# A change to a kernel

A Trainium2 kernel in raw Bass. Each change is traced through the code before it is run; then its result is given, and at the end why.

## The inputs

From the reference program:

~~~python
kernel_name = 'mk_decoder_postln_d1_seqx_r4_9ea57d'
~~~

The reference program's inputs, by name, type and shape:

~~~text
x: float32 [8, 256, 512]
ctx_2048: float32 [8, 256, 512]
mask_BxS2_ik0: int32 [8, 256]
L0_attn_W_Q: float32 [16, 512, 128]
L0_attn_W_K: float32 [16, 512, 128]
L0_attn_W_V: float32 [16, 512, 128]
L0_attn_W_O: float32 [16, 128, 512]
L0_attn_b_Q: float32 [16, 128]
L0_attn_b_K: float32 [16, 128]
L0_attn_b_V: float32 [16, 128]
L0_attn_b_O: float32 [512]
L0_xattn_Wq: float32 [512, 512]
L0_xattn_bq: float32 [512]
L0_xattn_Wk: float32 [512, 512]
L0_xattn_bk: float32 [512]
L0_xattn_Wv: float32 [512, 512]
L0_xattn_bv: float32 [512]
L0_xattn_Wo: float32 [512, 512]
L0_xattn_bo: float32 [512]
L0_xattn_ln_gamma: float32 [512]
L0_xattn_ln_beta: float32 [512]
L0_xattn_residual_scale: float32 []
L0_ffn_w1: float32 [2048, 512]
L0_ffn_b1: float32 [2048]
L0_ffn_gamma: float32 [2048]
L0_ffn_beta: float32 [2048]
L0_ffn_w2: float32 [512, 2048]
L0_ffn_b2: float32 [512]
~~~

## The kernel

This version passes the check below. Parts that the changes do not touch are left out, as marked.

~~~python
from contextlib import ExitStack
import concourse.bass as bass
from concourse import mybir
F32 = mybir.dt.float32
F32R = mybir.dt.float32r
BF16 = mybir.dt.bfloat16
I32 = mybir.dt.int32
ALU = mybir.AluOpType
ACT = mybir.ActivationFunctionType
AX_X = mybir.AxisListType.X
P = 128
def decoder_layer(nc, T, out):
    B, S, D = T["x"].shape
    HEADS = T["w_self"].shape[0] * 2
    GROUPS = HEADS // 2
    TILES = B * S // P
    PAIRS = B // 2
    CH = D // P
# ... lines 19 to 23 left out
    XD = D // XH
    CROSS_SCALE = 1.0 / float(XD) ** 0.5
    F = T["w1"].shape[2]
    FCH = F // P
    LN_EPS = 1e-5
    ROUND = 1.5 * 2.0 ** 23
    ctx = ExitStack()
    with ctx:
        def sem(name):
            return ctx.enter_context(nc.semaphore(name))
        def keep(name, shape, dt=F32):
            return ctx.enter_context(nc.sbuf_tensor(name, shape, dt))
        acc = keep("acc", [P, TILES, D])
        ident = keep("ident", [P, P])
# ... lines 38 to 43 left out
        psum = ctx.enter_context(nc.psum_tensor("psum", [P, 8 * 512], F32))
        bank = [psum[:, i * 512:(i + 1) * 512] for i in range(8)]
        xmax = keep("xmax", [P, TILES])
        recips = keep("recips", [P, TILES, 6], BF16)
        bias_rows = keep("bias_rows", [6, F], BF16)
# ... lines 49 to 90 left out
def self_attention(nc, T, env, keep):
    (acc, ident, bank, const_in, acc_in, o_added, UNITS, CH, D, W, S, LW, PAIRS, GROUPS, TILES,
     SELF_SCALE) = (env[n] for n in (
         "acc ident bank const_in acc_in o_added UNITS CH D W S LW PAIRS GROUPS TILES SELF_SCALE").split())
    F, recips, bias_rows = (env[n] for n in "F recips bias_rows".split())
# ... lines 96 to 100 left out
    psQ, psK, psV, psO, psS0, psS1, psT, psZ = bank
    psS = (psS0, psS1)
    with ExitStack() as ctx:
        def sem(name):
            return keep.enter_context(nc.semaphore(name))
        def sb(name, shape, dt=F32):
            return ctx.enter_context(nc.sbuf_tensor(name, shape, dt))
# ... lines 108 to 132 left out
        xT_in = [sem(f"xT_in{i}") for i in range(PAIRS)]
# ... lines 134 to 164 left out
        b1 = sb("b1", [P, 3, F // P])
        b1_parts = sb("b1_parts", [P, 3, F // P], BF16)
        def live(t, lag):
            return not isinstance(t, int) or 0 <= t - lag < UNITS
# ... lines 169 to 184 left out
        def o_bank(m):
            return psQ if isinstance(m, int) and m >= 2 * UNITS - 8 and m % 2 == 1 else psO
        def o_live(t, k):
            return live(t, 4) if k % 2 == 0 else live(t, 5)
        def sync(sp):
            xT = T["xT"]
            stages = [(stage[:, n % STG, :], T["w_self"][0, n], stage_in[n % STG]) for n in range(PIECES)]
            windows = [(acc[:, 4 * w:4 * w + 4, :], xT[:, :, w * W:(w + 1) * W], xT_in[w]) for w in range(PAIRS)]
            consts = [(dst[:], src, const_in) for dst, src in (
                (qk_bias, T["qk_bias"]), (cos, T["cos"]), (sin, T["sin"]), (tri, T["tri"]),
                (ident, T["ident"]), (v_bias, T["v_bias"].partition_broadcast(P)))]
# ... lines 196 to 205 left out
            pieces = nc.dram_tensor("b1_pieces", [3, F], BF16, kind="Internal").ap()
# ... lines 207 to 211 left out
            sp.dma_start(acc[:], T["x"].rearrange("b (j p) d -> p (b j) d", p=P)).then_inc(acc_in, 16)
# ... lines 213 to 216 left out
        def tensor(pe):
            def three(ps, pairs):
                last = None
                for n, (ah, al, bh, bl) in enumerate(pairs):
                    pe.matmul(ps, ah, bh, start=n == 0, stop=False)
                    pe.matmul(ps, ah, bl, start=False, stop=False)
                    last = pe.matmul(ps, al, bh, start=False, stop=n == len(pairs) - 1)
                return last
# ... lines 225 to 236 left out
            def project_v(t, k):
# ... lines 238 to 241 left out
                for j in range(2):
# ... lines 243 to 245 left out
                    last = three(psV[:, j * 256:(j + 1) * 256],
                                 [(x_hi[:, c, tok], x_lo[:, c, tok], wv[c][0], wv[c][1]) for c in range(CH)])
                last.then_inc(v_proj, 1)
# ... lines 249 to 257 left out
            def turn(u, b):
# ... lines 259 to 262 left out
                for n in range(3):
                    last = pe.transpose(psT[:, n * P:(n + 1) * P], p[:, b, n * P:(n + 1) * P], ident[:])
                last.then_inc(turned, 1)
            def mix(u, k, b):
# ... lines 267 to 274 left out
                last = pe.matmul(psZ[:, o + P:o + S], v[:, w % 2, 2 * b + 1, h * P:(h + 1) * P],
                                 pT[:, b, S:LW], start=False, stop=True)
                if b == 1:
                    last.then_inc(z_mm, 1)
# ... lines 279 to 320 left out
        def vector(dve):
            def split_x(w):
                for c in range(CH):
                    dve.wait_ge(x_rounded, w * CH + c + 1)
                    tok = slice(w * W, (w + 1) * W)
                    nc.vector.tensor_tensor(x_lo[:, c, tok], acc[:, w * CH + c, :], x_hi[:, c, tok].bitcast(F32),
                                            ALU.subtract).then_inc(x_split, 1)
            def split_bias():
# ... lines 329 to 331 left out
                nc.vector.tensor_tensor(b1[:, 1, :], b1[:, 0, :], b1_parts[:, 0, :], ALU.subtract).then_inc(b1_split, 1)
# ... lines 333 to 335 left out
                nc.vector.tensor_tensor(b1[:, 2, :], b1[:, 1, :], b1_parts[:, 1, :], ALU.subtract).then_inc(b1_split, 1)
# ... lines 337 to 341 left out
            def mask_and_max(u, b):
                dve.wait_ge(scores, u * 2 + b + 1)
                wait(dve, abs_ready, (u - 1) * 2 + b + 1)
                nc.vector.scalar_tensor_tensor(s[:, b, :], psS[b][:, 0:LW], SELF_SCALE, tri[:],
                                               ALU.mult, ALU.mult).then_inc(s_ready, 1)
# ... lines 347 to 352 left out
            def rope(t, k, which, g2):
# ... lines 354 to 356 left out
                bias = qk_bias[:, which, g2]
                for o, i, tab, dst in ((slice(0, P), slice(0, P), cos, rope_a),
# ... lines 359 to 361 left out
                    last = nc.vector.scalar_tensor_tensor(
                        dst[o, which, :].rearrange("p (b s) -> p b s", b=2),
                        ps[i, :].rearrange("p (b s) -> p b s", b=2), bias[i],
                        tab[i, :].unsqueeze(1).broadcast_to([n, 2, S]), ALU.add, ALU.mult)
                last.then_inc(qk_turned, 1)
            def times_sign(u, b):
                dve.wait_ge(e_ready, u * 2 + b + 1)
                wait(dve, turned, (u - 1) * 2 + b + 1)
                nc.vector.tensor_tensor(p[:, b, :], e[:, b, :], sgn[:, b, :], ALU.mult).then_inc(p_ready, 1)
            def invert(u, b):
                dve.wait_ge(total_ready, u * 2 + b + 1)
                nc.vector.tensor_scalar(total_e[:, b, :], total[:, b, :], 1e-6, None, ALU.add
# ... lines 374 to 377 left out
            def v_out(u, k, vb):
# ... lines 379 to 381 left out
                nc.vector.tensor_tensor(v[:, w % 2, 2 * h:2 * h + 2, :],
                                        psV[:, :].rearrange("p (j n) -> p j n", j=2),
                                        vb.unsqueeze(1).broadcast_to([P, 2, 256]), ALU.add
                                        ).then_inc(v_ready, 1)
            def z_low(u, k):
# ... lines 387 to 390 left out
                nc.vector.tensor_tensor(z_lo[:, w % 2, h, :], psZ[:, :], z_hi[:, w % 2, h, :].bitcast(F32),
                                        ALU.subtract).then_inc(z_ready, 1)
            def add_output(t, k, j):
# ... lines 394 to 398 left out
                tile = acc[:, 4 * w + first + j, :]
                nc.vector.tensor_tensor(tile, o_bank(n + j)[:, :], tile, ALU.add).then_inc(o_added, 1)
# ... lines 401 to 430 left out
        def scalar(act):
            def round_x(w):
                act.wait_ge(xT_in[w], 16)
                for c in range(CH):
                    nc.scalar.copy(x_hi[:, c, w * W:(w + 1) * W], acc[:, w * CH + c, :]).then_inc(x_rounded, 1)
# ... lines 436 to 441 left out
            def exps(u, b):
                act.wait_ge(max_ready, u * 2 + b + 1)
                act.wait_ge(abs_ready, u * 2 + b + 1)
                nc.scalar.activation(e[:, b, 0:P], e[:, b, 0:P], ACT.Exp, bias=neg_max[:, b, 0:1])
                nc.scalar.activation(e[:, b, P:LW], e[:, b, P:LW], ACT.Exp, bias=neg_max[:, b, 1:2]
# ... lines 447 to 453 left out
            def take_turned(u, b):
                act.wait_ge(turned, u * 2 + b + 1)
                wait(act, z_mm, u)
                nc.scalar.copy(pT[:, b, :], psT[:, 0:LW]).then_inc(pT_ready, 1)
# ... lines 458 to 482 left out
            round_x(0)
            for n in range(STG):
                round_piece(0, n)
            round_x(1)
            for n in range(STG, PIECES):
                round_piece(0, n)
            def emit(t, k, i):
# ... lines 490 to 506 left out
                if isinstance(t, int) and t + 2 < PAIRS:
                    round_x(t + 2)
            slots(act, emit)
        def gpsimd(pool):
            def split_low(n, g_done):
                pool.wait_ge(w_rounded, g_done + (n + 1))
                nc.gpsimd.tensor_tensor(w_lo[:, n, :], stage[:, n % STG, :], w_hi[:, n, :].bitcast(F32),
                                        ALU.subtract).then_inc(w_ready, 1)
            def add_rope(t, k, which):
                pool.wait_ge(qk_turned, t * 2 + which + 1)
                wait(pool, scores, (t - 2) * 2 + 2)
                nc.gpsimd.tensor_tensor(qk[:, k % 2, which, :], rope_a[:, which, :], rope_b[:, which, :],
                                        ALU.add).then_inc(qk_ready, 1)
            def norm(u, b):
                pool.wait_ge(inv_ready, u * 2 + b + 1)
                for rows, cols in ((0, slice(0, P)), (1, slice(P, LW))):
                    n = cols.stop - cols.start
                    last = nc.gpsimd.tensor_tensor(p[:, b, cols], p[:, b, cols],
                                                   inv[:, b, rows:rows + 1].broadcast_to([P, n]), ALU.mult)
                last.then_inc(p_normed, 1)
# ... lines 527 to 536 left out
            def emit(t, k, i):
# ... lines 538 to 546 left out
                elif live(t, 0):
# ... lines 548 to 556 left out
def cross_attention(nc, T, env, keep):
    (acc, ident, bank, o_added, x2_ready, B, CH, D, S, TILES, CROSS_SCALE, LN_EPS, UNITS) = (env[n] for n in (
        "acc ident bank o_added x2_ready B CH D S TILES CROSS_SCALE LN_EPS UNITS").split())
# ... lines 560 to 563 left out
    H = P // HEADS_IN
    ATTEND_DONE = TILES * 8
    psS, psA, psP, psO = bank[0:4], bank[4], (bank[5], bank[6]), bank[7]
    LIMIT = 50.0
    v_proj = env["shared_sems"]["v_proj"]
    with ExitStack() as ctx:
        def sem(name):
            return keep.enter_context(nc.semaphore(name))
        def sb(name, shape, dt=F32):
            return ctx.enter_context(nc.sbuf_tensor(name, shape, dt))
# ... lines 574 to 577 left out
        x1 = sb("x1", [P, 2, D])
# ... lines 579 to 582 left out
        b_o = sb("b_o", [P, D])
        vb = sb("vb", [P, D])
        ob = sb("ob", [P, D])
# ... lines 586 to 589 left out
        y = sb("y", [P, 2, D])
        qT = sb("qT", [P, 2, CH, S])
        kT = sb("kT", [P, 2, CH, S])
        v = sb("xv", [P, 2, 2, D])
# ... lines 594 to 600 left out
        gamma = sb("gamma", [P, D])
        beta = sb("beta", [P, D])
# ... lines 603 to 667 left out
        def live(b, back=0):
            return not isinstance(b, int) or 0 <= b - back < B
# ... lines 670 to 693 left out
        def tensor(pe):
            def three(ps, pairs):
                for n, (ah, al, bh, bl) in enumerate(pairs):
                    pe.matmul(ps, ah, bh, start=n == 0, stop=False)
                    pe.matmul(ps, ah, bl, start=False, stop=False)
                    last = pe.matmul(ps, al, bh, start=False, stop=n == len(pairs) - 1)
                return last
# ... lines 701 to 703 left out
            def project_k(b, o):
# ... lines 705 to 710 left out
                elif o == 1:
                    wait(pe, kq_out, b * 8)
                elif o == 2:
# ... lines 714 to 725 left out
            def turn_x(b, j):
                pe.wait_ge(x1_ready, b * 2 + j + 1)
                if j == 0:
                    pe.wait_ge(kq_out, b * 8 + 4)
                else:
                    pe.wait_ge(v_out, b * 2 + 2)
                for c in range(CH):
                    last = pe.transpose(psP[j][:, c * P:(c + 1) * P],
                                        x1[:, j, c * P:(c + 1) * P], ident[:])
                last.then_inc(t_mm, 1)
            def project_q(b, o):
# ... lines 737 to 740 left out
                elif o >= 2:
# ... lines 742 to 747 left out
            def score(b, par, c):
# ... lines 749 to 752 left out
                for kt in range(2):
                    for h in range(HEADS_IN):
                        rows = slice(h * H, (h + 1) * H)
                        last = pe.matmul(psS[h][:, kt * S:(kt + 1) * S], kT[rows, par, c, kt * P:(kt + 1) * P],
                                         qT[rows, par, c, :], start=True, stop=True)
                last.then_inc(s_mm, 1)
            def mix(b, par, c):
# ... lines 760 to 769 left out
                for h in range(HEADS_IN):
                    last = pe.matmul(psA[h * H:(h + 1) * H, S:2 * S], ones[:], e_sum[:, h, :], start=True, stop=True,
                                     tile_position=(0, h * H))
                last.then_inc(av_mm, 1)
            def output(b, par, j):
# ... lines 775 to 784 left out
                three((psP[1] if final else psO)[:, :], [(o_hi[:, par, c, tok], o_lo[:, par, c, tok], w_hi[:, O_ + c, :], w_lo[:, O_ + c, :])
                                  for c in range(CH)]).then_inc(o_mm, 1)
            def emit(b, par):
                for i in range(CH):
                    if live(b):
                        score(b, par, i)
                    if i == 2 and live(b + 1):
                        turn_x(b + 1, 0)
                        turn_x(b + 1, 1)
# ... lines 794 to 805 left out
        def vector(dve):
# ... lines 807 to 813 left out
            nc.vector.tensor_scalar(mask[:, :, 1], mask[:, :, 0], -1.0, LIMIT, ALU.add, ALU.mult).then_inc(consts, 1)
            nc.vector.tensor_tensor(rs2[:], rs[:], rs[:], ALU.mult).then_inc(consts, 1)
            nc.vector.tensor_scalar(q_bias_s[:], q_bias[:], CROSS_SCALE, None, ALU.mult).then_inc(consts, 1)
# ... lines 817 to 823 left out
            def norm(b, c):
# ... lines 825 to 830 left out
                nc.vector.scalar_tensor_tensor(o32[:, c % 2, :], psA[:, 0:S], 1.0 / (1.0 + 1e-8), inv[:],
                                               ALU.mult, ALU.mult).then_inc(normed, 1)
            def take_v(b, par, j):
                dve.wait_ge(v_mm, b * 2 + j + 1)
                nc.vector.tensor_tensor(v[:, par, j, :], psP[j][:, :], vb[:], ALU.add).then_inc(v_out, 1)
            def take_x(b, j):
                dve.wait_ge(t_rounded, b * 2 + j + 1)
                tok = slice(j * P, (j + 1) * P)
                nc.vector.tensor_tensor(x_lo[:, :, tok], psP[j][:, :].rearrange("p (c t) -> p c t", c=CH),
                                        x_hi[:, :, tok].bitcast(F32), ALU.subtract).then_inc(t_out, 1)
# ... lines 841 to 848 left out
            def guard_variance(n, b):
                dve.wait_ge(aggr_done[n], b * 2 + 2)
                wait(dve, rooted[n], b)
                if n == 1:
                    nc.vector.tensor_scalar(guard[:, n, :], mv[:, n, :, 1], rs2[:], LN_EPS, ALU.mult, ALU.add
                                            ).then_inc(guarded[n], 1)
                else:
                    nc.vector.tensor_scalar(guard[:, n, :], mv[:, n, :, 1], LN_EPS, None, ALU.add
                                            ).then_inc(guarded[n], 1)
            def x1_statistics(b):
                for j in range(2):
                    dve.wait_ge(biased, b * 2 + j + 1)
                    statistics(0, b, j, acc[:, tile_at(b, j), :], (x1_ready, b * 2))
                guard_variance(0, b)
            def x1_norm(b):
                dve.wait_ge(rooted[0], b + 1)
                wait(dve, x1_kept, b * 2)
                for j in range(2):
                    nc.vector.tensor_scalar(x1[:, j, :], acc[:, tile_at(b, j), :], mv[:, 0, j, 0:1],
                                            rstd[:, 0, j:j + 1], ALU.subtract, ALU.mult).then_inc(x1_ready, 1)
            def take_y(b, par, j):
                dve.wait_ge(o_mm, b * 2 + j + 1)
                wait(dve, summed, b * 2)
                ps = psP[1] if isinstance(b, int) and (b, j) == (B - 1, 1) else psO
                nc.vector.tensor_tensor(y[:, j, :], ps[:, :], ob[:], ALU.add).then_inc(y_out, 1)
# ... lines 874 to 877 left out
            def scale_y(b, par):
                dve.wait_ge(rooted[1], b + 1)
                wait(dve, z_done, b * 2)
                nc.vector.tensor_scalar(rstd_s[:], rstd[:, 1, :], rs[:], None, ALU.mult).then_inc(scaled, 1)
                dve.wait_ge(scaled, b + 1)
                for j in range(2):
                    nc.vector.tensor_scalar(y[:, j, :], y[:, j, :], mv[:, 1, j, 0:1], rstd_s[:, j:j + 1],
                                            ALU.subtract, ALU.mult).then_inc(z_done, 1)
            def finish_last():
                tile, res = y[:, 1, :], acc[:, TILES - 1, :]
                dve.wait_ge(z_done, TILES)
                nc.vector.tensor_tensor(tile, tile, gamma[:], ALU.mult).then_inc(last_step, 1)
                dve.wait_ge(x1_kept, TILES)
                dve.wait_ge(last_step, 1)
                nc.vector.tensor_tensor(tile, tile, beta[:], ALU.add).then_inc(last_step, 1)
                dve.wait_ge(last_step, 2)
                nc.vector.tensor_tensor(res, res, tile, ALU.add).then_inc(last_step, 1)
# ... lines 895 to 897 left out
                statistics(2, B - 1, 0, acc[:, TILES - 2, :], (x2_ready, (B - 1) * 2), TILES - 1)
                guard_variance(2, B - 1)
            def sum_statistics(b):
                for j in range(2):
                    dve.wait_ge(summed, b * 2 + j + 1)
                    statistics(2, b, j, acc[:, tile_at(b, j), :], (x2_ready, b * 2))
                guard_variance(2, b)
            def x2_norm(b):
                dve.wait_ge(rooted[2], b + 1)
                for j in range(2):
                    nc.vector.tensor_scalar(acc[:, tile_at(b, j), :], acc[:, tile_at(b, j), :], mv[:, 2, j, 0:1],
                                            rstd[:, 2, j:j + 1], ALU.subtract, ALU.mult).then_inc(x2_ready, 1)
            def x2_max(b):
                for j in range(2):
                    dve.wait_ge(x2_ready, b * 2 + j + 1)
                    nc.vector.tensor_reduce(xmax[:, bass.ds(b * 2 + j, 1)], acc[:, tile_at(b, j), :], AX_X, ALU.max,
                                            apply_absolute_value=True).then_inc(x_maxed, 1)
            def emit(b, par):
                for i in range(CH):
                    if live(b):
                        clip(b, i)
                    if i == 2 and live(b + 1):
                        take_x(b + 1, 0)
                        take_x(b + 1, 1)
# ... lines 922 to 925 left out
                    if isinstance(b, int) and b == -1 and i == 2:
                        for n in range(O_, PIECES):
                            dve.wait_ge(w_rounded, n + 1)
                            nc.vector.tensor_tensor(w_lo[:, n, :], stage[:, n % STG, :],
                                                    w_hi[:, n, :].bitcast(F32), ALU.subtract).then_inc(wo_ready, 1)
# ... lines 931 to 945 left out
                    if i == 2:
# ... lines 947 to 950 left out
                        elif live(b, 2):
# ... lines 952 to 956 left out
        def scalar(act):
# ... lines 958 to 971 left out
            def take_k(b, par, o):
                act.wait_ge(kq_mm, b * 8 + o + 1)
                nc.scalar.activation(kT[:, par, o, :], psP[(0, 1, 1, 0)[o]][:, 0:S], ACT.Identity,
                                     bias=k_bias[:, o:o + 1]).then_inc(kq_out, 1)
            def take_q(b, par, o):
                act.wait_ge(kq_mm, b * 8 + 4 + o + 1)
                nc.scalar.activation(qT[:, par, o, :], psP[o % 2][:, 0:S], ACT.Identity, scale=CROSS_SCALE,
                                     bias=q_bias_s[:, o:o + 1]).then_inc(kq_out, 1)
            def round_x(b, j):
                act.wait_ge(t_mm, b * 2 + j + 1)
                tok = slice(j * P, (j + 1) * P)
                nc.scalar.copy(x_hi[:, :, tok], psP[j][:, :].rearrange("p (c t) -> p c t", c=CH)
                               ).then_inc(t_rounded, 1)
            def keep_x(b, j):
                act.wait_ge(x1_ready, b * 2 + j + 1)
                nc.scalar.copy(acc[:, tile_at(b, j), :], x1[:, j, :]).then_inc(x1_kept, 1)
            def exps(b, par, c, heads):
# ... lines 989 to 991 left out
                for h in heads:
                    act.wait_ge(clipped, n * HEADS_IN + h + 1)
                    for kt in range(2):
                        part = e[:, c % 2, h, kt * S:(kt + 1) * S]
                        last = nc.scalar.activation(part, part, ACT.Exp, scale=mask_now[:, par, kt, 0:1],
                                                    bias=mask_now[:, par, kt, 1:2])
                    last.then_inc(e_ready, 1)
# ... lines 999 to 1001 left out
            def emit(b, par):
                for i in range(CH):
# ... lines 1004 to 1006 left out
                    if i == 2 and live(nb):
                        round_x(nb, 0)
                        round_x(nb, 1)
# ... lines 1010 to 1018 left out
                    if live(nb):
                        if i < 2:
                            take_k(nb, npar, 2 * i + 1)
                        elif i == 2:
# ... lines 1023 to 1037 left out
        def gpsimd(pool):
            def split_low(n):
                pool.wait_ge(w_rounded, n + 1)
                nc.gpsimd.tensor_tensor(w_lo[:, n, :], stage[:, n % STG, :], w_hi[:, n, :].bitcast(F32),
                                        ALU.subtract).then_inc(w_ready, 1)
            def split_c(b):
                pool.wait_ge(c_rounded, b + 1)
                nc.gpsimd.tensor_tensor(c_lo[:], c_raw[:], c_hi[:].bitcast(F32), ALU.subtract).then_inc(c_ready, 1)
            def split_o(b, par, c):
                pool.wait_ge(o_rounded, b * CH + c + 1)
                nc.gpsimd.tensor_tensor(o_lo[:, par, c, :], o32[:, c % 2, :], o_hi[:, par, c, :].bitcast(F32),
                                        ALU.subtract).then_inc(o_ready, 1)
            def sum_e(b, c):
                pool.wait_ge(e_ready, (b * CH + c + 1) * HEADS_IN)
                wait(pool, av_mm, b * CH + c)
                nc.gpsimd.tensor_tensor(e_sum[:], e[:, c % 2, :, 0:S], e[:, c % 2, :, S:2 * S], ALU.add
                                        ).then_inc(e_summed, 1)
            def add_bias(b):
                for j in range(2):
                    tile = acc[:, tile_at(b, j), :]
                    nc.gpsimd.tensor_tensor(tile, tile, b_o[:], ALU.add).then_inc(biased, 1)
# ... lines 1059 to 1062 left out
            def finish_y(b, par):
                for j in range(1 if isinstance(b, int) and b == B - 1 else 2):
# ... lines 1065 to 1068 left out
                    nc.gpsimd.tensor_tensor(tile, tile, gamma[:], ALU.mult).then_inc(gammaed, 1)
                    pool.wait_ge(gammaed, b * 2 + j + 1)
                    nc.gpsimd.tensor_tensor(tile, tile, beta[:], ALU.add).then_inc(betaed, 1)
                    pool.wait_ge(x1_kept, b * 2 + j + 1)
                    pool.wait_ge(betaed, b * 2 + j + 1)
                    nc.gpsimd.tensor_tensor(acc[:, tile_at(b, j), :], acc[:, tile_at(b, j), :], tile, ALU.add
# ... lines 1075 to 1100 left out
                        if live(b, 1):
                            root(1, b - 1, (scaled, b - 1))
                    if i == 3:
                        if live(b + 2):
                            if not (isinstance(b, int) and b + 2 == 0):
                                split_c(b + 2)
            bodies(pool, emit)
        return {"sync": sync, "tensor": tensor, "vector": vector, "scalar": scalar, "gpsimd": gpsimd}
def feed_forward(nc, T, out, env, keep):
    (acc, ident, bank, psum, x2_ready, out_done, B, CH, D, F, FCH, TILES, LN_EPS, ROUND, ones, w_part, w_sum, w_mean,
     w_inv, rnd, xmax, recips, bias_rows) = (env[n] for n in (
         "acc ident bank psum x2_ready out_done B CH D F FCH TILES LN_EPS ROUND ones w_part w_sum w_mean w_inv rnd "
         "xmax recips bias_rows").split())
# ... lines 1114 to 1120 stand in the diff
            return keep.enter_context(nc.semaphore(name))
        def sb(name, shape, dt=F32):
            return ctx.enter_context(nc.sbuf_tensor(name, shape, dt))
        raw1 = sb("raw1", [P, 3, QUARTER])
        spare = sb("fspare", [P, F])
        raw2 = sb("raw2", [P, 3, QUARTER])
        gamma = sb("gamma1", [P, F])
        raw_last = sb("raw_last", [P, 2, QUARTER])
        w_raw = [[raw1[:, 0, :], raw1[:, 1, :], raw1[:, 2, :], raw_last[:, 0, :]],
                 [raw2[:, 0, :], raw2[:, 1, :], raw2[:, 2, :], raw_last[:, 1, :]]]
        w1 = sb("w1", [P, CH, F], BF16)
        w2 = sb("w2", [P, FCH, D], BF16)
        beta = sb("beta1", [P, F])
# ... lines 1134 to 1141 stand in the diff
        yb = sb("yb", [P, 2, D])
        m_half = sb("fm_half", [P, 1])
        nrnd = sb("nrnd", [P, 1])
        xg = sb("xg", [P, TILES])
        xsc = sb("xsc", [P, TILES])
        xd = sb("xd", [P, TILES])
        xr = sb("xr", [P, 3, TILES])
        gsum = sb("gsum", [P, 2, 2])
        nm = sb("nm", [P, 2])
        ss = sb("ss", [P, 2])
        ve = sb("ve", [P, 2])
        rstd = sb("frstd", [P, 2])
        hmax = sb("hmax", [P, 2])
        hg = sb("hg", [P, 2])
        hs = sb("hs", [P, 2])
        hd = sb("hd", [P, TILES])
        ystats = sb("ystats", [P, 2, 6])
        ymv = sb("ymv", [P, 2, 2])
        yv = sb("yv", [P, 2])
# ... lines 1161 to 1174 stand in the diff
            sems = env["shared_sems"]
            sp.wait_ge(sems["kq_mm"], B * 8)
            sp.wait_ge(sems["c_ready"], B)
            sp.wait_ge(sems["x1_kept"], TILES)
            sp.wait_ge(sems["xw_ready"], 12)
            sp.wait_ge(sems["wo_ready"], CH)
            for n, name in enumerate(("w1", "w2")):
                whole = T[name].rearrange("p a b -> p (a b)")
                for c in range(4):
                    sp.dma_start(w_raw[n][c], whole[:, c * QUARTER:(c + 1) * QUARTER]).then_inc(w_in[n][c], 16)
            sp.wait_ge(sems["xo_mm"], TILES)
            sp.dma_start(gamma[:], T["gamma1"].partition_broadcast(P)).then_inc(small_in["gamma1"], 16)
        def sync(sp):
# ... lines 1188 to 1196 stand in the diff
            if n == 0:
                pe.wait_ge(env["shared_sems"]["kq_out"], B * 8)
            pe.wait_ge(s["w_folded"], n + 1)
            pe.matmul(psW[n][:, 0:1], ones[:], w_sum[:, n:n + 1], start=True, stop=True).then_inc(s["w_meant"], 1)
        def tensor(pe):
            def turn_recips(j):
                ps = psH[j].bitcast(BF16)
# ... lines 1204 to 1220 stand in the diff
                    pe.wait_ge(s["rT_ready"], 4)
                    pe.wait_ge(env["shared_sems"]["rows_in"], 3 * 16)
                if f % 2 == 0 and t > 0:
                    pe.wait_ge(s["gelu_ready"], (t - 1) * 2 + f // 2 + 1)
                cols = slice(f * 512, (f + 1) * 512)
# ... lines 1226 to 1269 stand in the diff
            dve.wait_ge(w_in[n][c], 16)
            nc.vector.tensor_reduce(w_part[:, n, c:c + 1], w_raw[n][c], AX_X, ALU.add, apply_absolute_value=True
                                    ).then_inc(s["w_totals"], 1)
        def fold(dve, n):
            dve.wait_ge(s[("w_totals", "w2_totals")[n]], 4)
            nc.vector.tensor_reduce(w_sum[:, n:n + 1], w_part[:, n, :], AX_X, ALU.add).then_inc(s["w_folded"], 1)
        def weight_scale(dve, n):
            col = slice(n, n + 1)
            dve.wait_ge(s["w_meant"], n + 1)
            nc.vector.tensor_scalar(w_mean[:, col], psW[n][:, 0:1], 1.0 / (D * F), EPS, ALU.mult, ALU.max
                                    ).then_inc(s["w_meaned"], 1)
            dve.wait_ge(s["w_meaned"], n + 1)
            nc.vector.reciprocal(w_inv[:, col], w_mean[:, col]).then_inc(s["w_inverted"], 1)
        def cut_weight(dve, n, c):
            flat = (w1, w2)[n][:].rearrange("p a b -> p (a b)")
            dve.wait_ge(s["w_shifted"], n * 4 + c + 1)
            nc.vector.tensor_scalar(flat[:, c * QUARTER:(c + 1) * QUARTER], w_raw[n][c], ROUND, 1.0,
                                    ALU.subtract, ALU.min).then_inc(s["w_cut"], 1)
        def floor_weight(dve, n):
            flat = (w1, w2)[n][:].rearrange("p a b -> p (a b)")
# ... lines 1290 to 1296 left out
        def shift_weight(act, n):
            act.wait_ge(s["w_inverted"], n + 1)
            for c in range(4):
                nc.scalar.activation(w_raw[n][c], w_raw[n][c], ACT.Identity, scale=w_inv[:, n:n + 1], bias=rnd[:]
                                     ).then_inc(s["w_shifted"], 1)
        def vector_ahead(dve, b, i):
            if (b, i) == (B - 1, 1):
                nc.vector.memset(ones[:], 1.0)
                nc.vector.memset(rnd[:], ROUND)
                abs_sum(dve, 0, 0)
                abs_sum(dve, 0, 1)
            elif (b, i) == (B - 1, 2):
                abs_sum(dve, 0, 2)
            elif (b, i) == (B, 1):
                abs_sum(dve, 0, 3)
                fold(dve, 0)
            elif (b, i) == (B, 2):
                fold(dve, 1)
            elif (b, i) == (B, 3):
                weight_scale(dve, 0)
                weight_scale(dve, 1)
            elif (b, i) == (B + 1, 1):
                cut_weight(dve, 0, 0)
                cut_weight(dve, 0, 1)
            elif (b, i) == (B + 1, 3):
# ... lines 1322 to 1324 left out
        def tensor_ahead(pe, b, i):
            if (b, i) == (B, 2):
                total_weight(pe, 0)
            elif (b, i) == (B, 3):
                total_weight(pe, 1)
        def scalar_ahead(act, b, i):
# ... lines 1331 to 1333 left out
            elif (b, i) == (B, 0):
                abs_sum_2(act, 2)
                abs_sum_2(act, 3)
            elif (b, i) == (B, 3):
# ... lines 1338 to 1340 left out
        def vector(dve):
            dve.wait_ge(x2_ready, TILES)
            nc.vector.memset(m_half[:], -0.5)
            nc.vector.memset(nrnd[:], -ROUND)
            nc.vector.tensor_copy(ident_b[:], ident[:]).then_inc(s["fconsts"], 1)
            dve.wait_ge(env["x_maxed"], TILES)
            nc.vector.tensor_scalar(xg[:], xmax[:], EPS, 1.0 / QMAX, ALU.max, ALU.mult).then_inc(s["x_guarded"], 1)
            dve.wait_ge(s["x_guarded"], 1)
            nc.vector.reciprocal(xsc[:], xg[:]).then_inc(s["x_scaled"], 1)
            nc.vector.tensor_scalar(xd[:], xg[:], w_mean[:, 0:1], None, ALU.mult).then_inc(s["x_guarded"], 1)
            dve.wait_ge(s["x_guarded"], 2)
            nc.vector.reciprocal(xr[:, 0, :], xd[:]).then_inc(s["r_set"], 1)
            dve.wait_ge(s["r_set"], 1)
            nc.vector.tensor_copy(recips[:, :, 0:3], xr[:, 0, :].unsqueeze(2).broadcast_to([P, TILES, 3])
                                  ).then_inc(s["r_split"], 1)
            dve.wait_ge(s["r_split"], 1)
            nc.vector.tensor_tensor(xr[:, 1, :], xr[:, 0, :], recips[:, :, 0], ALU.subtract).then_inc(s["r_set"], 1)
            dve.wait_ge(s["r_set"], 2)
            nc.vector.tensor_copy(recips[:, :, 3:5], xr[:, 1, :].unsqueeze(2).broadcast_to([P, TILES, 2])
                                  ).then_inc(s["r_split"], 1)
            dve.wait_ge(s["r_split"], 2)
            nc.vector.tensor_tensor(xr[:, 2, :], xr[:, 1, :], recips[:, :, 3], ALU.subtract).then_inc(s["r_set"], 1)
            dve.wait_ge(s["r_set"], 3)
            nc.vector.tensor_copy(recips[:, :, 5], xr[:, 2, :]).then_inc(s["r_split"], 1)
            def mean(t):
                dve.wait_ge(s["gelu_ready"], t * 2 + 2)
                if t > 1:
                    dve.wait_ge(s["squared"], t - 1)
                p = t % 2
                nc.vector.tensor_scalar(nm[:, p:p + 1], gsum[:, p, 0:1], gsum[:, p, 1:2], -1.0 / F, ALU.add, ALU.mult
                                        ).then_inc(s["mean_ready"], 1)
            def scale_gamma(t):
                dve.wait_ge(s["mean_ready"], t + 1)
                if t == 0:
# ... lines 1375 to 1381 stand in the diff
            def norm_h(t):
                dve.wait_ge(s["rooted"], t + 1)
                dve.wait_ge(s["u_ready"], t + 1)
                if t == 0:
                    dve.wait_ge(small_in["beta1"], 16)
                p = t % 2
                nc.vector.scalar_tensor_tensor(hn[:, t % 3, :], hn[:, t % 3, :], rstd[:, p:p + 1], beta[:],
                                               ALU.mult, ALU.add).then_inc(s["hn_ready"], 1)
            def scale_h(t):
                p = t % 2
                dve.wait_ge(s["hn_ready"], t + 1)
                nc.vector.tensor_reduce(hmax[:, p:p + 1], hn[:, t % 3, :], AX_X, ALU.max, apply_absolute_value=True
                                        ).then_inc(s["h_maxed"], 1)
                dve.wait_ge(s["h_maxed"], t + 1)
                if t > 1:
                    dve.wait_ge(s["d2_ready"], t - 1)
                nc.vector.tensor_scalar(hg[:, p:p + 1], hmax[:, p:p + 1], EPS, 1.0 / QMAX, ALU.max, ALU.mult
                                        ).then_inc(s["h_guarded"], 1)
                dve.wait_ge(s["h_guarded"], t + 1)
                if t > 1:
                    dve.wait_ge(s["rounded"], t - 1)
                nc.vector.reciprocal(hs[:, p:p + 1], hg[:, p:p + 1]).then_inc(s["h_scaled"], 1)
            def take_y(t):
                p = t % 2
                dve.wait_ge(s["f2"], t + 1)
                dve.wait_ge(s["d2_ready"], t + 1)
# ... lines 1408 to 1414 stand in the diff
                dve.wait_ge(s["y_stat"], t + 1)
# ... lines 1416 to 1436 stand in the diff
        def scalar(act):
            act.wait_ge(x2_ready, TILES)
            def sign_weight(c):
                flat = w2[:].rearrange("p a b -> p (a b)")
                act.wait_ge(s["w_shifted"], 4 + c + 1)
                nc.scalar.activation(flat[:, c * QUARTER:(c + 1) * QUARTER], w_raw[1][c], ACT.Sign, bias=nrnd[:]
                                     ).then_inc(s["w2_quantised"], 1)
            def take_recips(j):
                act.wait_ge(s["r_turned"], j + 1)
                nc.scalar.copy(rT[:, 4 * j:4 * j + 4, :].rearrange("p t n -> p (t n)"), psH[j].bitcast(BF16)[0:6, 0:4 * P]
                               ).then_inc(s["rT_ready"], 1)
            def gelu(t, half):
                act.wait_ge(s["f1"], t * 4 + half * 2 + 2)
# ... lines 1450 to 1452 left out
                nc.scalar.activation(h[:, p, half * 1024:(half + 1) * 1024], psum[:, half * 1024:(half + 1) * 1024],
                                     ACT.Gelu, scale=xd[:, t:t + 1], accum_out=gsum[:, p, half:half + 1]
                                     ).then_inc(s["gelu_ready"], 1)
            def square(t):
                p = t % 2
                act.wait_ge(s["mean_ready"], t + 1)
                if t > 1:
                    act.wait_ge(s["vared"], t - 1)
                nc.scalar.activation(spare[:], h[:, p, :], ACT.Square, bias=nm[:, p:p + 1], accum_out=ss[:, p:p + 1]
                                     ).then_inc(s["squared"], 1)
            def round_h(t):
                p = t % 2
# ... lines 1465 to 1507 stand in the diff
                    pool.wait_ge(small_in["b2"], 16)
                nc.gpsimd.tensor_tensor(acc[:, t, :], acc[:, t, :], b2[:], ALU.add).then_inc(s["acc_biased"], 1)
            def root_h(t):
                p = t % 2
                pool.wait_ge(s["squared"], t + 1)
                nc.gpsimd.tensor_scalar(ve[:, p:p + 1], ss[:, p:p + 1], 1.0 / F, LN_EPS, ALU.mult, ALU.add
                                        ).then_inc(s["vared"], 1)
                pool.wait_ge(s["vared"], t + 1)
                if t > 1:
                    pool.wait_ge(s["hn_ready"], t - 1)
                nc.gpsimd.tensor_tensor(rstd[:, p:p + 1], ve[:, p:p + 1], m_half[:], ALU.pow).then_inc(s["rooted"], 1)
            def scale_out(t):
                p = t % 2
                pool.wait_ge(s["h_guarded"], t + 1)
                nc.gpsimd.tensor_tensor(hd[:, t:t + 1], hg[:, p:p + 1], w_mean[:, 1:2], ALU.mult
                                        ).then_inc(s["d2_ready"], 1)
            def norm_y(t):
                p = t % 2
                pool.wait_ge(s["y_aggr"], t + 1)
                nc.gpsimd.tensor_scalar(yv[:, p:p + 1], ymv[:, p, 1:2], LN_EPS, 1.0, ALU.add, ALU.mult
                                        ).then_inc(s["y_guarded"], 1)
                pool.wait_ge(s["y_guarded"], t + 1)
                nc.gpsimd.tensor_tensor(yr[:, p:p + 1], yv[:, p:p + 1], m_half[:], ALU.pow).then_inc(s["y_rooted"], 1)
                pool.wait_ge(s["y_rooted"], t + 1)
                nc.gpsimd.tensor_scalar(ym[:, p:p + 1], ymv[:, p, 0:1], -1.0, yr[:, p:p + 1], ALU.mult, ALU.mult
                                        ).then_inc(s["y_centred"], 1)
# ... lines 1534 to 1545 stand in the diff
                if live(t - 1):
                    scale_out(t - 1)
                if live(t - 3):
                    norm_y(t - 3)
        return {"sync": sync, "tensor": tensor, "vector": vector, "scalar": scalar, "gpsimd": gpsimd}
def kernel(**inputs):
    import numpy as np
    import concourse.bacc as bacc
    from concourse.bass_utils import run_bass_kernel_spmd
    a = {k: np.asarray(v) for k, v in inputs.items()}
    x = a["x"]
    B, S, D = x.shape
    H, _, E = a["L0_attn_W_Q"].shape
    C = D // P
# ... lines 1560 to 1566 left out
    wo = a["L0_attn_W_O"].reshape(H // 2, 2, E, D)
    w_self = np.stack([wq[:, 0], wk[:, 0], wv[:, 0], wv[:, 1], wq[:, 1], wk[:, 1], wo[:, 0], wo[:, 1]], axis=1)
    def out_chunks(w):
        return w.reshape(C, P, C, P).transpose(0, 3, 2, 1).reshape(C, P, D)
    def in_chunks(w):
        return w.T.reshape(C, P, D)
# ... lines 1573 to 1578 left out
    arrays = {
        "x": x,
        "xT": x.reshape(B * S, C, P).transpose(2, 1, 0),
# ... lines 1582 to 1587 left out
        "ident": np.eye(P, dtype=np.float32),
        "w1": a["L0_ffn_w1"].T.reshape(C, P, -1).transpose(1, 0, 2),
        "w2": a["L0_ffn_w2"].T.reshape(-1, P, D).transpose(1, 0, 2),
# ... lines 1591 to 1602 left out
    for name, value in arrays.items():
        value = np.ascontiguousarray(value)
        feeds[name + "_dram"] = value
        T[name] = nc.dram_tensor(name + "_dram", value.shape, mybir.dt.from_np(value.dtype), kind="ExternalInput").ap()
    out = nc.dram_tensor("out_dram", (B, S, D), F32, kind="ExternalOutput").ap()
# ... lines 1608 to 1611 left out
~~~

## The check

Each version is built for the chip and then run in the instruction-level simulator with its race detector on. The run must end, and the outputs must be finite and agree with the reference within bounds. A version can fail by a data race, a semaphore race, a deadlock, NaN or inf, wrong values, a read of memory that it has not written, or a refusal by the build. The simulator fills memory that was never written with NaN and refuses most reads of bytes that still belong to an earlier tile. The race detector takes semaphore waits and drains, with what follows from them, as order. Queue order serves between TensorE's matmuls and transposes, except in the row-tile case below; on another engine it does not order a compute instruction's write after an earlier compute instruction's read, whatever the distance. It also counts as data races, when nothing orders them, two engines on one PSUM bank and 32-partition quadrant, reads included; two matmuls from different row tiles of one tiling mode into one bank and quadrant; and two Pool instructions in which different Q7 cores both read or both write the same 16 partitions, the cores being counted from each operand's start partition. A wait on an engine's compute instruction covers its earlier compute instructions. Most reads of SBUF or PSUM bytes last written under another tensor's name are refused, padding included.

## Change 1, to the kernel above

~~~diff
--- before.py
+++ after.py
@@ -1114,7 +1114,7 @@
     QUARTER = D * F // P // 4
     QMAX = 127.0
     EPS = 1e-5
-    psH, psT, psO = bank[0:4], bank[4:7], bank[7]
+    psH, psO = bank[0:4], (bank[7], bank[6])
     psW = (bank[5], bank[0])
     with ExitStack() as ctx:
         def sem(name):
@@ -1134,8 +1134,10 @@
         b2 = sb("b2", [P, D])
         h = sb("h", [P, 2, F])
         hn = raw1
+        hq = sb("hq", [P, 2, F], BF16)
         hT = sb("hT", [P, 2, FCH, P], BF16)
         xs = sb("xs", [P, 2, D])
+        xq = sb("xq", [P, 2, D], BF16)
         xT = sb("xT", [P, 3, CH, P], BF16)
         rT = sb("rT", [6, TILES, P], BF16)
         ident_b = sb("ident_b", [P, P], BF16)
@@ -1161,14 +1163,16 @@
         yr = sb("yr", [P, 2])
         ym = sb("ym", [P, 2])
         names = ("w_totals w2_totals w_folded w_meant w_meaned w_inverted w_shifted w_cut w_quantised w2_quantised "
-                 "fconsts x_guarded x_scaled r_set r_split r_turned rT_ready xs_ready x_turned xT_ready f1 "
+                 "fconsts x_guarded x_scaled r_set r_split r_turned rT_ready xs_ready xq_ready f1 "
                  "gelu_ready mean_ready u_ready squared vared rooted hn_ready h_maxed h_guarded h_scaled d2_ready "
-                 "rounded h_turned hT_ready f2 acc_biased y_ready y_stat y_aggr y_guarded y_rooted y_centred "
+                 "rounded hq_ready f2 acc_biased y_ready y_stat y_aggr y_guarded y_rooted y_centred "
                  "y_normed").split()
         s = {n: sem("f_" + n) for n in names}
         w_in = [[sem(f"w{n + 1}_in{c}") for c in range(4)] for n in range(2)]
         small_in = {n: sem(n + "_in") for n in ("gamma1", "beta1", "b2")}
         out_done2 = [out_done, sem("out_done1")]
+        xT_in = [sem(f"xT_in_{i}") for i in range(3)]
+        hT_in = [sem(f"hT_in_{i}") for i in range(2)]
         def live(t):
             return 0 <= t < TILES
         def load_weights(sp):
@@ -1188,9 +1192,28 @@
             sp.wait_ge(x2_ready, TILES)
             for dst, src in ((beta, "beta1"), (b2, "b2")):
                 sp.dma_start(dst[:], T[src].partition_broadcast(P)).then_inc(small_in[src], 16)
-            for t in range(TILES):
+            def turn_x(t):
+                sp.wait_ge(s["xq_ready"], t + 1)
+                if t > 2:
+                    sp.wait_ge(s["f1"], (t - 2) * 4)
+                sp.dma_start(xT[:, t % 3, :, :], xq[:, t % 2, :], transpose=True).then_inc(xT_in[t % 3], 16)
+            def turn_h(t):
+                sp.wait_ge(s["hq_ready"], t + 1)
+                if t > 1:
+                    sp.wait_ge(s["f2"], t - 1)
+                sp.dma_start(hT[:, t % 2, :, :], hq[:, t % 2, :], transpose=True).then_inc(hT_in[t % 2], 16)
+            def put_y(t):
                 sp.wait_ge(s["y_normed"], t + 1)
                 sp.dma_start(T["out"][t], yb[:, t % 2, :]).then_inc(out_done2[t % 2], 16)
+            turn_x(0)
+            turn_x(1)
+            for t in range(TILES + 5):
+                if live(t + 2):
+                    turn_x(t + 2)
+                if live(t - 2):
+                    turn_h(t - 2)
+                if live(t - 4):
+                    put_y(t - 4)
             for done in out_done2:
                 sp.wait_ge(done, TILES // 2 * 16)
         def total_weight(pe, n):
@@ -1204,17 +1227,9 @@
                 for i in range(4):
                     last = pe.transpose(ps[0:6, i * P:(i + 1) * P], recips[:, 4 * j + i, :], ident_b[:])
                 last.then_inc(s["r_turned"], 1)
-            def turn_x(t):
-                pe.wait_ge(s["xs_ready"], t + 1)
-                n = 5 * (t - 2) + 4
-                if live(t - 5):
-                    pe.wait_ge(s["hT_ready"], (t - 5) * 4 + 2)
-                for c in range(CH):
-                    last = pe.transpose(psT[n % 3][:, c * P:(c + 1) * P], xs[:, t % 2, c * P:(c + 1) * P], ident[:])
-                last.then_inc(s["x_turned"], 1)
             def up(t, f):
                 if f == 0:
-                    pe.wait_ge(s["xT_ready"], t + 1)
+                    pe.wait_ge(xT_in[t % 3], (t // 3 + 1) * 16)
                     if t == 0:
                         pe.wait_ge(s["w_quantised"], 1)
                 if t == 0:
@@ -1226,44 +1241,23 @@
                 for c in range(CH):
                     pe.matmul(psH[f], xT[:, t % 3, c, :], w1[:, c, cols], start=c == 0, stop=False)
                 pe.matmul(psH[f], rT[:, t, :], bias_rows[:, cols], start=False, stop=True).then_inc(s["f1"], 1)
-            def turn_h(t, g):
-                if g == 0:
-                    pe.wait_ge(s["rounded"], t + 1)
-                if g == 0 and t > 0:
-                    pe.wait_ge(s["hT_ready"], (t - 1) * 4 + 3)
-                elif g == 1 and t > 0:
-                    pe.wait_ge(s["hT_ready"], (t - 1) * 4 + 4)
-                elif g == 2:
-                    pe.wait_ge(s["xT_ready"], min(t + 4, TILES - 1) + 1)
-                elif g == 3:
-                    pe.wait_ge(s["hT_ready"], t * 4 + 1)
-                n = 5 * (t + 3) + g
-                for c in range(4):
-                    k = 4 * g + c
-                    last = pe.transpose(psT[n % 3][:, c * P:(c + 1) * P], hn[:, t % 3, k * P:(k + 1) * P], ident[:])
-                last.then_inc(s["h_turned"], 1)
             def down(t):
                 if t == 0:
                     pe.wait_ge(s["w2_quantised"], 4)
-                if t > 0:
-                    pe.wait_ge(s["y_ready"], t)
+                if t > 1:
+                    pe.wait_ge(s["y_ready"], t - 1)
+                pe.wait_ge(hT_in[t % 2], (t // 2 + 1) * 16)
                 for k in range(FCH):
-                    if k % 4 == 0:
-                        pe.wait_ge(s["hT_ready"], t * 4 + k // 4 + 1)
-                    last = pe.matmul(psO, hT[:, t % 2, k, :], w2[:, k, :], start=k == 0, stop=k == FCH - 1)
+                    last = pe.matmul(psO[t % 2], hT[:, t % 2, k, :], w2[:, k, :], start=k == 0, stop=k == FCH - 1)
                 last.then_inc(s["f2"], 1)
             pe.wait_ge(s["fconsts"], 1)
             pe.wait_ge(s["r_split"], 3)
             for j in range(4):
                 turn_recips(j)
-            for t in range(-2, TILES + 3):
+            for t in range(TILES + 3):
                 for f in range(4):
                     if live(t):
                         up(t, f)
-                    if live(t - 3):
-                        turn_h(t - 3, f)
-                if live(t + 2):
-                    turn_x(t + 2)
                 if live(t - 3):
                     down(t - 3)
         def abs_sum(dve, n, c):
@@ -1375,7 +1369,7 @@
                     dve.wait_ge(small_in["gamma1"], 16)
                     dve.wait_ge(s["w_quantised"], 1)
                 if t > 2:
-                    dve.wait_ge(s["h_turned"], (t - 3) * 4 + 4)
+                    dve.wait_ge(s["hq_ready"], t - 2)
                 p = t % 2
                 nc.vector.scalar_tensor_tensor(hn[:, t % 3, :], h[:, p, :], nm[:, p:p + 1], gamma[:], ALU.add, ALU.mult
                                                ).then_inc(s["u_ready"], 1)
@@ -1408,7 +1402,7 @@
                 dve.wait_ge(s["acc_biased"], t + 1)
                 if t > 1:
                     dve.wait_ge(out_done2[p], t // 2 * 16)
-                nc.vector.scalar_tensor_tensor(yb[:, p, :], psO, hd[:, t:t + 1], acc[:, t, :], ALU.mult, ALU.add
+                nc.vector.scalar_tensor_tensor(yb[:, p, :], psO[p], hd[:, t:t + 1], acc[:, t, :], ALU.mult, ALU.add
                                                ).then_inc(s["y_ready"], 1)
                 dve.wait_ge(s["y_ready"], t + 1)
                 nc.vector.bn_stats(ystats[:, p, :], yb[:, p, :]).then_inc(s["y_stat"], 1)
@@ -1416,21 +1410,12 @@
                 if t > 1:
                     dve.wait_ge(s["y_centred"], t - 1)
                 nc.vector.bn_aggr(ymv[:, p, :], ystats[:, p, :]).then_inc(s["y_aggr"], 1)
-            def take_x(t):
-                dve.wait_ge(s["x_turned"], t + 1)
-                if t > 2:
-                    dve.wait_ge(s["f1"], (t - 2) * 4)
-                n = 5 * (t - 2) + 4
-                nc.vector.tensor_scalar(xT[:, t % 3, :, :].rearrange("p c n -> p (c n)"), psT[n % 3], ROUND, QMAX,
-                                        ALU.subtract, ALU.min).then_inc(s["xT_ready"], 1)
-            for t in range(-2, TILES + 3):
+            for t in range(TILES + 3):
                 if live(t):
                     mean(t)
                     scale_gamma(t)
                 if live(t - 3):
                     take_y(t - 3)
-                if live(t + 2):
-                    take_x(t + 2)
                 if live(t):
                     norm_h(t)
                     scale_h(t)
@@ -1465,43 +1450,38 @@
                 act.wait_ge(s["h_scaled"], t + 1)
                 nc.scalar.activation(hn[:, t % 3, :], hn[:, t % 3, :], ACT.Identity, scale=hs[:, p:p + 1], bias=rnd[:]
                                      ).then_inc(s["rounded"], 1)
-            def take_h(t, g):
-                act.wait_ge(s["h_turned"], t * 4 + g + 1)
-                if t > 1 and g == 0:
-                    act.wait_ge(s["f2"], t - 1)
-                n = 5 * (t + 3) + g
-                nc.scalar.activation(hT[:, t % 2, 4 * g:4 * g + 4, :].rearrange("p c n -> p (c n)"), psT[n % 3],
-                                     ACT.Identity, bias=nrnd[:]).then_inc(s["hT_ready"], 1)
+            def cut_h(t):
+                act.wait_ge(s["rounded"], t + 1)
+                if t > 1:
+                    act.wait_ge(hT_in[t % 2], t // 2 * 16)
+                nc.scalar.activation(hq[:, t % 2, :], hn[:, t % 3, :], ACT.Identity, bias=nrnd[:]
+                                     ).then_inc(s["hq_ready"], 1)
             act.wait_ge(s["fconsts"], 1)
             for j in range(4):
                 take_recips(j)
             for c in range(4):
                 sign_weight(c)
-            for t in range(0, TILES + 3):
-                if live(t - 3):
-                    take_h(t - 3, 0)
+            for t in range(TILES + 1):
                 if live(t):
                     gelu(t, 0)
-                if live(t - 3):
-                    take_h(t - 3, 1)
-                    take_h(t - 3, 2)
-                if live(t):
                     gelu(t, 1)
-                if live(t - 3):
-                    take_h(t - 3, 3)
-                if live(t):
                     square(t)
                 if live(t - 1):
                     round_h(t - 1)
+                    cut_h(t - 1)
         def gpsimd(pool):
             pool.wait_ge(s["fconsts"], 1)
             def round_x(t):
                 if t == 0:
                     pool.wait_ge(s["x_scaled"], 1)
-                if t > 1:
-                    pool.wait_ge(s["x_turned"], t - 1)
                 nc.gpsimd.tensor_scalar(xs[:, t % 2, :], acc[:, t, :], xsc[:, t:t + 1], ROUND, ALU.mult, ALU.add
                                         ).then_inc(s["xs_ready"], 1)
+            def cut_x(t):
+                pool.wait_ge(s["xs_ready"], t + 1)
+                if t > 1:
+                    pool.wait_ge(xT_in[(t - 2) % 3], ((t - 2) // 3 + 1) * 16)
+                nc.gpsimd.tensor_scalar(xq[:, t % 2, :], xs[:, t % 2, :], 1.0, -ROUND, ALU.mult, ALU.add
+                                        ).then_inc(s["xq_ready"], 1)
             def bias_acc(t):
                 pool.wait_ge(s["xs_ready"], t + 1)
                 if t == 0:
@@ -1534,12 +1514,13 @@
                 pool.wait_ge(s["y_centred"], t + 1)
                 nc.gpsimd.tensor_scalar(yb[:, p, :], yb[:, p, :], yr[:, p:p + 1], ym[:, p:p + 1], ALU.mult, ALU.add
                                         ).then_inc(s["y_normed"], 1)
-            round_x(0)
-            round_x(1)
-            round_x(2)
+            for t in range(3):
+                round_x(t)
+                cut_x(t)
             for t in range(0, TILES + 3):
                 if live(t + 3):
                     round_x(t + 3)
+                    cut_x(t + 3)
                 if live(t):
                     bias_acc(t)
                     root_h(t)
~~~

### Trace

1. The diff, in order.
   - `psH, psO = bank[0:4], (bank[7], bank[6])`: three transpose banks go; the down output alternates over banks 7 and 6.
   - New `hq` [P, 2, F] BF16 and `xq` [P, 2, D] BF16.
   - Names: `x_turned`, `xT_ready`, `h_turned`, `hT_ready` go; `xq_ready`, `hq_ready`, three `xT_in`, two `hT_in` arrive.
   - `sync`: `turn_x`, `turn_h` as transposing DMAs, and `put_y`.
   - `tensor`: transposes go; `up` and `down` wait on DMA semaphores; loop starts at 0.
   - `vector`: `take_x` goes; `scale_gamma` waits on `hq_ready`; `take_y` reads `psO[p]`.
   - `scalar`: `cut_h` replaces `take_h`.
   - `gpsimd`: `round_x` loses a wait; `cut_x` added.

2. Banks. Bank 6 was `psP[1]` in cross attention, last read by `take_y` of the final tile. The phase-three uses of bank 6 all start behind `x2_ready`, which that read precedes. `down(0)` uses bank 7, `down(1)` bank 6, `down(2)` bank 7 after `y_ready >= 1`, which is `take_y(0)`. `down(15)` waits for 14, so `take_y(13)` has left bank 6. PE and VectorE stay in different banks. Closed by `pe.wait_ge(s["y_ready"], t - 1)`.

3. Sizes. `4*j + i` up to 15 gives TILES = 16. `acc[:, 4*w:4*w+4, :]` holding W = 2S columns per row and `psP[j][:, :]` added to `vb` give D = 512, CH = 4. Four columns blocks of 512 give F = 2048, FCH = 16, QUARTER = 2048. The new tensors cost 2·2048·2 = 8192 and 2·512·2 = 2048 bytes per partition, 10240 together, which is not small growth.

4. Does the third phase still fit? Its printed large tensors in bytes per partition: `raw1` 24576, `spare` 8192, `raw2` 24576, `gamma` 8192, `raw_last` 16384, `w1` 16384, `w2` 16384, `beta` 8192, `b2` 2048, `h` 16384, `hq` 8192, `hT` 8192, `xs` 4096, `xq` 2048, `xT` 3072, `rT` 4096, `ident_b` 256, `yb` 4096. Sum 175360. The small ones (`m_half` through `ym`) add 616 unpadded: 175976. `hn = raw1` costs nothing.
   Kept for the whole kernel: `acc` 16·512·4 = 32768, `ident` 512, `xmax` 64, `recips` 192, `bias_rows` 4096. Sum 37632; the allocator reserves six-partition tensors on all partitions. Total 213608. `ones`, a matmul's stationary operand over 128 columns, is another 512 if F32, and the weight scalars some 60 bytes, so about 214180.
   The Trainium skill, SBUF page, gives 224 KiB active less 16 KiB descriptor scratch, about 208 KiB, which is 212992. Even the printed lines alone are 616 above it. Before the change the same sum is 203368, or 203940 with the extras, which fits.

5. Is anything in that sum freed before the rest is taken? Every tensor goes through `ctx.enter_context` in one `ExitStack` around `feed_forward`, while `acc`, `ident` and `bias_rows` sit on the outer stack. All are live together. The construction of the builder object stands in left-out lines, so a smaller scratch set there cannot be excluded; nothing printed sets one.

6. `xT_in` counts. DMA t adds 16 to `xT_in[t % 3]`. `up(0)` wants 16 on 0, `up(3)` 32 on 0, `up(15)` 96 on 0, the sixth. DMA 3 needs `f1 >= 4`, after `up(0)` passed its wait. Can Pool's wait in `cut_x(2)` (16 on 0) be met by DMA 3? DMA 3 needs `xq_ready >= 4`, produced by `cut_x(3)`, later than that wait. Each value has one source.

7. `hT_in`. `cut_h(2)` waits 16 on 0, and `turn_h(2)` needs `hq_ready >= 3`, so the increment follows. `down(0)` wants 16; `turn_h(2)` also needs `f2 >= 1`. `down(15)` wants 128 on 1, its eighth DMA. Exact.

8. `round_x` lost its wait: does `round_x(2)` overwrite `xs[:, 0]` while `cut_x(0)` reads it? Program order does not settle a Pool write after a read. Between them `cut_x(1)` waits `xs_ready >= 2`, the increment of `round_x(1)`, issued after `cut_x(0)`. A wait on an engine's compute instruction covers earlier compute instructions of that engine. The same holds for every later t.

9. `hn` and `hq`. `scale_gamma(3)` rewrites slot 0 after `hq_ready >= 1`, that is `cut_h(0)`. `cut_h` waits for `rounded` before reading the in-place result. `hq` reuse waits for the DMA two back.

10. Values and operands. `xs - ROUND` and `hn - ROUND` are integers of magnitude at most 127, exact in BF16, so losing the upper clamp costs nothing. Pool touches only SBUF. The transposes are 2-byte, 128 partitions, to SBUF and from SP, one stream, as the skill's DMA page wants. How the builder orders a [128, 4, 128] destination against a [128, 512] source the Trainium skill does not say.

11. Hang? SP trip 0 issues `turn_x(2)`, after Pool's `cut_x(2)` saw DMA 0. Trip 1: `turn_x(3)` needs `up(0)`. Trip 5: `turn_x(7)` needs `up(4)` and `cut_x(7)` in Pool trip 4, after `norm_y(0)`, after `down(0)`, whose transpose left SP in trip 2. `turn_h(3)` needs `down(1)`, PE trip 4; its data left in trip 3. Last: `turn_h(15)` in trip 17, `put_y(15)` in trip 19, inside 21 trips. Every dependence points backwards.

12. Weighing. Synchronisation of the new path closes throughout. The footprint does not: 213608 bytes from printed lines against 212992, met at allocation, before any schedule matters. The remaining doubts are the unseen scratch setting, which could make room, and the transpose layout. The forecast is that the build finds no space for the two added BF16 buffers.

Verdict before the run: the build refuses it (chance of passing: 33 in 100).

### Result

The version passed the check. It also gave the right result on a Trainium2 chip.

## Why change 1 passed

A near version failed with a semaphore race:

~~~text
SemaphoreRace: PE (I-3713) waits for semaphore $215 f_xT_ready >= 16, which can be met by SP (I-226) (incremented it to 16) and also by SP (I-228) (incremented it to 32): on hardware the wait may pass after either.
~~~

From that version to this one (the hunks that bear on the fault; 3 others are left out):

~~~diff
--- before.py
+++ after.py
@@ -1172,4 +1172,6 @@
         small_in = {n: sem(n + "_in") for n in ("gamma1", "beta1", "b2")}
         out_done2 = [out_done, sem("out_done1")]
+        xT_in = [sem(f"xT_in_{i}") for i in range(3)]
+        hT_in = [sem(f"hT_in_{i}") for i in range(2)]
         def live(t):
             return 0 <= t < TILES
@@ -1195,10 +1197,10 @@
                 if t > 2:
                     sp.wait_ge(s["f1"], (t - 2) * 4)
-                sp.dma_start(xT[:, t % 3, :, :], xq[:, t % 2, :], transpose=True).then_inc(s["xT_ready"], 16)
+                sp.dma_start(xT[:, t % 3, :, :], xq[:, t % 2, :], transpose=True).then_inc(xT_in[t % 3], 16)
             def turn_h(t):
                 sp.wait_ge(s["hq_ready"], t + 1)
                 if t > 1:
                     sp.wait_ge(s["f2"], t - 1)
-                sp.dma_start(hT[:, t % 2, :, :], hq[:, t % 2, :], transpose=True).then_inc(s["hT_ready"], 16)
+                sp.dma_start(hT[:, t % 2, :, :], hq[:, t % 2, :], transpose=True).then_inc(hT_in[t % 2], 16)
             def put_y(t):
                 sp.wait_ge(s["y_normed"], t + 1)
@@ -1228,5 +1230,5 @@
             def up(t, f):
                 if f == 0:
-                    pe.wait_ge(s["xT_ready"], (t + 1) * 16)
+                    pe.wait_ge(xT_in[t % 3], (t // 3 + 1) * 16)
                     if t == 0:
                         pe.wait_ge(s["w_quantised"], 1)
@@ -1478,5 +1480,5 @@
                 pool.wait_ge(s["xs_ready"], t + 1)
                 if t > 1:
-                    pool.wait_ge(s["xT_ready"], (t - 1) * 16)
+                    pool.wait_ge(xT_in[(t - 2) % 3], ((t - 2) // 3 + 1) * 16)
                 nc.gpsimd.tensor_scalar(xq[:, t % 2, :], xs[:, t % 2, :], 1.0, -ROUND, ALU.mult, ALU.add
                                         ).then_inc(s["xq_ready"], 1)
~~~

The easiest place to break is the completion count of the transposing DMAs. SP issues `turn_x(0)` and `turn_x(1)` back to back; the second waits only for `xq_ready >= 2`, so both can be in flight.

The near version put all the `turn_x` transposes on one semaphore, `f_xT_ready`, and the `turn_h` transposes on another, `f_hT_ready`. Its message says the PE wait for `f_xT_ready >= 16` can be met by I-226 (to 16) and by I-228 (to 32); likely these are the first two transposes. The deciding rule is in the message, and the Trainium skill's DMA page supports it: engines finish independently, and two in-flight DMAs sharing one semaphore can fill each other's count. PE could then read slot 0 of `xT` before it had all landed; no chip run of that version is shown.

This version gives each slot its own semaphore: `.then_inc(xT_in[t % 3], 16)`, waited on by `pe.wait_ge(xT_in[t % 3], (t // 3 + 1) * 16)`. The next DMA on that semaphore, `turn_x(3)`, waits for `f1 >= 4`, which comes only after `up(0)` has passed its wait. Pool's wait in `cut_x(2)` for 16 on slot 0 is equally exact, because DMA 3 needs `xq_ready >= 4`, which Pool produces later. `up(15)` wants 96, the sixth increment. The simulator and the chip run both passed.

The trace in hindsight. Step 4 went wrong, and step 12 rested on it. Its byte sum recounts correctly: 175976 + 37632 = 213608. The error was to take the Trainium skill's "≈208 KiB usable", 212992 bytes, as an exact limit of this build and let an excess of 616 bytes decide.

The same page gives 224 KiB active, 229376 bytes, which the sum is well under. It ties the 16 KiB difference to the SWDGE descriptor ring, while every `dma_start` printed is issued as `sp.dma_start`. With the scratch setting left out of the print, the limit was uncertain beforehand for this kernel. The build passed, so the 208 KiB figure did not bind here; how the allocator sets its limit is not shown.

Step 5 noted the doubt about the scratch, yet step 12 still ranked the overflow first. Step 6 closed the semaphore risk correctly, but did not state why separate semaphores matter: `turn_x(0)` and `turn_x(1)` overlap. Step 10's open question about transpose layout is settled by the correct result.

To carry over. When engine copies become DMAs with several in flight, check for each wait whether another DMA on that semaphore can start before the wait has passed without being ordered after the increments that the wait counts. A space sum a few hundred bytes over an approximate limit should not decide the forecast while the scratch setting behind that limit is unseen.
